# A change to a kernel

A Trainium2 kernel in raw Bass. Each change is traced through the code before it is run; then its result is given, and at the end why.

## The kernel

This version passes the check below. Parts that the changes do not touch are left out, as marked.

~~~python
import concourse.bass as bass
from concourse import mybir
from contextlib import ExitStack
def xattn_moe_kernel(nc, x, ctx, mask, Ws, W, w, b, Wcw, bcw, Wcb, bcb, gate_w, gate_b, w1, b1, w2, b2, out):
    fp32 = mybir.dt.float32
    i32 = mybir.dt.int32
    u32 = mybir.dt.uint32
    f32r = mybir.dt.float32r
    ALU = mybir.AluOpType
    ACT = mybir.ActivationFunctionType
    X = mybir.AxisListType.X
    ds = bass.ds
    P = 128
    B, S, D = x.shape
    T = ctx.shape[1]
    E, _, FF = w1.shape
    DC = D // P
    NI = S // P
    NF = FF // P
    TOK = B * S
    CAP = -(-5 * TOK // (4 * E))
    NS = CAP // P
    assert NS * P == CAP and NF % 8 == 0 and B % 2 == 0
    G = 4
    NG = -(-T // G)
    TP = NG * G
    HB_ = B // 2
    EPS = 1e-5
    NEG = 1e30
    BIG = 1.0e6
    MAGIC = 1597463007.0
    PAY = D + 4
    QF = 2
    NU = NF // QF
    NW = 4
    assert NU % 2 == 0 and NS == NW + 1 and NU >= 4
    buf = nc.dram_tensor("dispatched", (E * CAP, PAY), fp32, kind="Internal").ap()
    out_rows = out.rearrange("b s d -> (b s) d")
    st = ExitStack()
    with st:
        def sb(name, shape, dt=fp32):
            return st.enter_context(nc.sbuf_tensor(name, shape, dt))
        def sem(name):
            return st.enter_context(nc.semaphore(name))
        def phase():
            return st.enter_context(ExitStack())
        def part(stack, name, shape, dt=fp32):
            return stack.enter_context(nc.sbuf_tensor(name, shape, dt))[(slice(None),) * len(shape)]
# ... lines 49 to 53 left out
        ones = sb("ones", [P, P])
        onesel = sb("onesel", [P, G, G])
        wsel = sb("wsel", [P, G, G])
        w_col = sb("w_col", [P, DC])
        b_col = sb("b_col", [P, DC])
        wc_col = sb("wc_col", [P, 2, DC])
# ... lines 60 to 76 left out
        ln_st = sb("ln_st", [P, B, NI, 6])
        ln_mv = sb("ln_mv", [P, B, NI, 2])
        mean_x = sb("mean_x", [P, B, NI])
        var_x = sb("var_x", [P, B, NI])
        rstd_x = sb("rstd_x", [P, B, NI], i32)
        std_x = sb("std_x", [P, B, NI])
        shift_x = sb("shift_x", [P, B, NI])
        rsq_v = sb("rsq_v", [P, B, NI])
        rsq_t = sb("rsq_t", [P, 2, B, NI])
        rstd_2 = sb("rstd_2", [P, 1, NI], i32)
        affine = sb("affine", [P, 6, NI])
        mx = sb("mx", [P, NI])
        nd = sb("nd", [P, 3, NI])
        rden = sb("rden", [P, NI])
        ws_in = sb("ws_in", [P, 2, NI])
        ws = sb("ws", [P, 2, NI])
        lg = sb("lg", [P, NI, E])
        lgd = sb("lgd", [P, NI, E])
        lraw = [sb(f"lraw{k}", [P, 3, NI, E]) for k in (0, 1)]
        counts_in = sb("counts_in", [P, 3, NI, E])
        lge = sb("lge", [P, NI, E])
        eq = sb("eq", [P, NI, E])
        onehot = sb("onehot", [P, NI, E])
        top = sb("top", [P, 2, NI])
        psum_e = sb("psum_e", [P, NI])
        run = sb("run", [P, NI + 1, E])
        cume = sb("cume", [P, 2, NI, E])
        pos = sb("pos", [P, 5, NI])
        out_idx = sb("out_idx", [P, NS], u32)
        load_n = sb("load_n", [1, 3, E])
        tile_edge = sb("tile_edge", [1, E, NS - 1])
        past_tile = sb("past_tile", [1, E, NS - 1])
        attention = phase()
        prelude = phase()
        Ws_sb = part(prelude, "Ws_sb", [P, DC, D])
        ctx_sb = part(prelude, "ctx_sb", [T, B, D])
        W_sb = part(prelude, "W_sb", [P, DC, D])
        perm = part(prelude, "perm", [T, B, T])
        wc_wide = part(prelude, "wc_wide", [P, 2, DC, P])
        ctxT = part(prelude, "ctxT", [P, DC, B, T])
        maskw = part(prelude, "maskw", [T, B, P])
        b1rows = part(prelude, "b1rows", [E * NF, P])
        gw_rows = part(prelude, "gw_rows", [E, D])
        blank = part(prelude, "blank", [P, PAY])
        prelude.close()
        h_ring = part(attention, "h_ring", [P, G, DC, S])
        partial = part(attention, "partial", [P, 2, S])
        rho_rows = part(attention, "rho_rows", [G, S])
        z = part(attention, "z", [P, NI, T])
        pw = part(attention, "pw", [P, 2, NI, T])
        pay = [part(attention, f"pay{k}", [P, NI, PAY]) for k in (0, 1)]
        logit_rows = part(attention, "logit_rows", [E, S])
        W_high = part(attention, "W_high", [P, DC, D], f32r)
        W_low = part(attention, "W_low", [P, DC, D], f32r)
        xn = part(attention, "xn", [P, NI, D])
        xnT_high = part(attention, "xnT_high", [P, DC, S], f32r)
        xnT_low = part(attention, "xnT_low", [P, DC, S], f32r)
        featT = [part(attention, f"featT{k}", [P, DC, S]) for k in (0, 1)]
        txtT = part(attention, "txtT", [P, DC, B, TP])
        bias_row = part(attention, "bias_row", [P, B, T])
        cw_row = part(attention, "cw_row", [P, B, T])
        cb_row = part(attention, "cb_row", [P, B, T])
        x_all = part(attention, "x_all", [P, B, NI, D])
        attention.close()
        experts = phase()
        w1s = [part(experts, f"w1s{k}", [P, DC, QF * P]) for k in (0, 1)]
        w2s = [part(experts, f"w2s{k}", [P, QF, D]) for k in (0, 1)]
        xin = part(experts, "xin", [P, 2, NS, PAY])
        hx = [part(experts, f"hx{k}", [P, D]) for k in (0, 1)]
        y_out = part(experts, "y_out", [P, NS, D])
        b2wide = part(experts, "b2wide", [P, 2, D])
        relu_out = part(experts, "relu_out", [P, QF, CAP])
        xh = part(experts, "xh", [P, 2, DC, CAP], f32r)
        xl = part(experts, "xl", [P, 2, DC, CAP], f32r)
        w1h = [part(experts, f"w1h{k}", [P, DC, QF * P], f32r) for k in (0, 1)]
        w1l = [part(experts, f"w1l{k}", [P, DC, QF * P], f32r) for k in (0, 1)]
        w2h = [part(experts, f"w2h{k}", [P, QF, D], f32r) for k in (0, 1)]
        w2l = [part(experts, f"w2l{k}", [P, QF, D], f32r) for k in (0, 1)]
        hh = [part(experts, f"hh{k}", [P, QF, CAP], f32r) for k in (0, 1)]
        hl = [part(experts, f"hl{k}", [P, QF, CAP], f32r) for k in (0, 1)]
        PS = st.enter_context(nc.psum_tensor("PS", [P, 8, 512], fp32))
        bankA = [PS[:, q, :] for q in (0, 1, 6, 7)]
        bankP = [PS[:, 2, :], PS[:, 3, :]]
        bankR = PS[0:G, 2:4, :]
        bankT = PS[:, 4, :]
        bankL = PS[:, 5, :]
        bankY = PS[:, 0:NS, :]
        bankH = [PS[:, 5, :], PS[:, 6, :]]
        bankH4 = PS[:, 7, :]
        s_const = sem("const_built")
        s_mask = sem("mask_loaded")
        s_ctx = sem("keys_loaded")
        s_Ws = sem("key_projection_loaded")
        s_ldw = sem("small_weights_loaded")
        s_ldW = sem("W_loaded")
        s_x = [sem(f"x_loaded_{n}") for n in range(B)]
        s_blank = sem("slots_blanked")
# ... lines 174 to 186 left out
        s_Wsplit = sem("W_split")
        s_clear = sem("psum_cleared")
        s_afull = sem("bankA_filled")
        s_afree = sem("bankA_read")
        s_h = sem("tanh_ready")
        s_sum = sem("partial_ready")
        s_gch = sem("partial_chain")
        s_hfree = sem("rho_key_done")
        s_rfree = sem("bankR_read")
        s_row = sem("rho_group_transposed")
# ... lines 197 to 246 left out
        def z_half(rows, hf):
            return rows[:, hf * HB_:(hf + 1) * HB_, :].rearrange("p b t -> p (b t)")
        WIDE = NW * P
        HP = QF + 1
        FILLS = [s for p in range(NU // 2 - 1) for s in (p, p + 2)]
        assert sorted(set(FILLS)) == list(range(NS))
        PRE_FILLS = B + 2 + 2 * DC
        EPI_STEPS = 31
        RUN_STEPS = 14
        def wait_apart(engine, semaphore, value):
            value = value if isinstance(value, int) else engine.to_reg(value)
            engine.wait_ge(s_const, 1)
            engine.wait_ge(semaphore, value)
        block = st.enter_context(nc.Block())
        @block.sync
        def _(sp):
            def load_x(n):
                sp.dma_start(x_all[:, n, :, :], x[n].rearrange("(i p) d -> p i d", p=P)).then_inc(s_x[n], 16)
# ... lines 265 to 272 left out
            def load_w1(e, i, k):
                sp.dma_start(w1s[k][:, :, :], w1[ds(e, 1), :, ds(i * QF * P, QF * P)]
                             .rearrange("e (c p) f -> p (e c) f", p=P)).then_inc(s_w1[k], 16)
            def load_w2(e, i, k):
                sp.dma_start(w2s[k][:, :, :], w2[ds(e, 1), ds(i * QF * P, QF * P), :]
                             .rearrange("e (g p) d -> p (e g) d", p=P)).then_inc(s_w2[k], 16)
            def batch(bb, k):
                sp.wait_ge(s_x2, bb + 1)
                sp.dma_start(out[bb].rearrange("(i p) d -> p i d", p=P), pay[k][:, :, 0:D]).then_inc(s_store[k], 16)
# ... lines 282 to 288 left out
            def load_rows(e):
                sp.dma_start(xin[:, ds(e % 2, 1), :, :].rearrange("p k s d -> p (k s) d"),
                             buf[ds(e * CAP, CAP), :].rearrange("(s p) d -> p s d", p=P)).then_inc(s_xin, 16)
                sp.dma_start(b2wide[:, ds(e % 2, 1), :].rearrange("p k d -> p (k d)"),
                             b2[ds(e, 1), :].broadcast_to([P, D])).then_inc(s_b2, 16)
# ... lines 294 to 298 left out
            load_rows(0)
            def expert(e, last):
                def ahead(j, i, k, e_to, i_to, rows=False):
                    sp.wait_ge(s_w1l, j + 1)
                    load_w1(e_to, i_to, k)
                    if rows:
                        sp.wait_ge(s_yr, e * NS + 1)
                        load_rows(e + 1)
                    sp.wait_ge(s_w2l, j + 1)
                    load_w2(e_to, i_to, k)
                ahead(e * NU, 0, 0, e, 2)
                ahead(e * NU + 1, 1, 1, e, 3, rows=not last)
                with sp.Fori(0, NU // 2 - 2) as p:
                    for k in (0, 1):
                        ahead(e * NU + 2 * p + 2 + k, 2 * p + 2 + k, k, e, 2 * p + 4 + k)
                if not last:
                    for k in (0, 1):
                        ahead(e * NU + NU - 2 + k, NU - 2 + k, k, e + 1, k)
            with sp.Fori(0, E - 1) as e:
                expert(e, False)
            expert(E - 1, True)
            for k in (0, 1):
# ... lines 321 to 324 left out
        def _(pool):
            pool.memset(ones[:, :], 1.0).then_inc(s_const, 1)
            pool.memset(ident[:, :], 0.0).then_inc(s_const, 1)
            pool.memset(blank[:, :], 0.0).then_inc(s_const, 1)
            pool.memset(onesel[:, :, :], 0.0).then_inc(s_const, 1)
            pool.memset(txtT[:, :, :, T:TP], 0.0).then_inc(s_const, 1)
            pool.memset(run[:, :, :], 0.0).then_inc(s_const, 1)
# ... lines 332 to 348 left out
            pool.affine_select(out=triu[:, :], in_=ones[:, :], compare_op=ALU.is_ge, fill=0.0,
                               base=0, pattern=[[1, P]], channel_multiplier=-1).then_inc(s_const, 1)
            pool.affine_select(out=onesel[:, :, :], in_=onesel[:, :, :], compare_op=ALU.not_equal, fill=1.0,
                               base=0, pattern=[[1, G], [-1, G]], channel_multiplier=0).then_inc(s_const, 1)
            pool.memset(blank[:, PAY - 1:PAY], BIG).then_inc(s_const, 1)
# ... lines 354 to 363 left out
            def batch(bb, k):
                wait_apart(pool, s_lread, bb + 3)
                step = 0
                def link(ins):
                    nonlocal step
                    step += 1
                    ins.then_inc(s_run, 1)
                    wait_apart(pool, s_run, bb * RUN_STEPS + step)
# ... lines 372 to 394 left out
                for i in range(NI):
                    pool.indirect_dma_start(buf, bass.IndirectOffsetOnAxis(ap=slot_idx[k][:, i:i + 1], axis=0),
                                            pay[k][:, i, :], None, bounds_check=E * CAP - 1,
                                            oob_is_err=False).then_inc(s_scat, 16)
                pool.wait_ge(s_scat, (bb + 1) * NI * 16)
                pool.sem_inc(s_payfree, 1)
# ... lines 401 to 405 left out
            with pool.Fori(0, E) as e:
                for s in range(NS):
                    wait_apart(pool, s_yr, e * NS + s + 2)
                    pool.indirect_dma_start(out_rows, bass.IndirectOffsetOnAxis(ap=out_idx[:, s:s + 1], axis=0),
                                            y_out[:, s, :], None, bounds_check=TOK - 1,
                                            oob_is_err=False).then_inc(s_yo, 16)
                pool.wait_ge(s_yo, (e + 1) * NS * 16)
                pool.sem_inc(s_yfree, 1)
        @block.scalar
        def _(act):
            act.dma_start(gw_rows[:, :], gate_w).then_inc(s_ldw, 16)
            act.dma_start(b1rows[:, :], b1.rearrange("e (f p) -> (e f) p", p=P)).then_inc(s_ldw, 16)
            act.dma_start(w_col[:, :], w.rearrange("(c p) o -> p (c o)", p=P),
                          allow_slow_non_contiguous=True).then_inc(s_ldw, 16)
            act.dma_start(b_col[:, :], b.rearrange("o (c p) -> p (o c)", p=P),
# ... lines 421 to 428 left out
            def x_highs(n):
                for c in range(DC):
                    wait_apart(act, s_afull, n * 2 * DC + c + 1)
                    act.activation(xnT_high[:, c, :], bankA[c], ACT.Copy).then_inc(s_xnhigh, 1)
            def column(tensor, n, i):
                return tensor[:, ds(n, 1), i:i + 1].rearrange("p b i -> p (b i)")
            def normalise(n):
                for i in range(NI):
                    ins = act.activation(xn[:, i, :], x_all[:, ds(n, 1), i, :].rearrange("p b d -> p (b d)"),
                                         ACT.Identity, bias=column(shift_x, n, i),
                                         scale=column(rstd_x.bitcast(fp32), n, i))
                ins.then_inc(s_xn, 1)
            f = 0
            def filled():
                nonlocal f
                f += 1
                act.wait_ge(s_preA, f)
                return bankP[(f - 1) % 2]
            for n in range(B):
                bk = filled()
                act.activation(ctxT[:, :, n, :], bk[:, 0:DC * T].rearrange("p (c t) -> p c t", c=DC),
                               ACT.Copy).then_inc(s_preF, 1)
            for hf in (0, 1):
                bk = filled()
                act.activation(z_half(bias_row, hf), bk[:, 0:HB_ * T], ACT.Copy).then_inc(s_preF, 1)
            act.wait_ge(s_ldW, 16)
            act.activation(W_high[:, :, :], W_sb[:, :, :], ACT.Copy).then_inc(s_Wsplit, 1)
            act.wait_ge(s_ldw, 9 * 16)
            for c in range(DC):
                for hf in (0, 1):
                    bk = filled()
                    act.activation(txtT[:, c, hf * HB_:(hf + 1) * HB_, 0:T],
                                   bk[:, 0:HB_ * T].rearrange("p (b t) -> p b t", b=HB_),
                                   ACT.Identity, bias=b_col[:, c:c + 1]).then_inc(s_preF, 1)
            assert f == PRE_FILLS
# ... lines 464 to 470 left out
            def gate_exp(bb):
                act.wait_ge(s_lgd, bb + 1)
                act.activation(lge[:, :, :], lgd[:, :, :], ACT.Exp).then_inc(s_lge, 1)
            def batch(bb, ib, k, last):
                n = act.value_load(ctl[0:1, 0, ds(bb, 1)], min_val=1, max_val=NG)
                k0 = act.value_load(ctl[0:1, 1, ds(bb, 1)], min_val=0, max_val=B * NG)
                wait_apart(act, s_afree, 2 * DC * (bb + 1))
                with act.Fori(0, n) as g:
                    for t in range(G):
                        wait_apart(act, s_hfree, (k0 + g) * G + t + 1)
                        for c in range(DC):
                            ins = act.activation(h_ring[:, t, c, :], featT[k][:, c, :], ACT.Tanh,
                                                 bias=txtT[:, c, ds(bb, 1), ds(g * G + t, 1)].rearrange("p b t -> p (b t)"))
                        ins.then_inc(s_h, 1)
                if not last:
                    x_highs(bb + 2)
                act.wait_ge(s_zs, bb + 1)
                act.activation(z[:, :, :], z[:, :, :], ACT.Exp).then_inc(s_exp, 1)
                gate_exp(bb)
                if not last:
                    normalise((bb + 3) % B)
                act.wait_ge(s_wsin, bb + 1)
# ... lines 493 to 501 left out
            with act.Fori(0, HB_ - 1) as i:
                for k in (0, 1):
                    batch(2 * i + k, i, k, False)
            for k in (0, 1):
                batch(B - 2 + k, HB_ - 1, k, True)
            gate_exp(B)
            act.wait_ge(s_tiles, 1)
            def w1_high(j, k, n):
                act.wait_ge(s_w1[k], (n + 1) * 16)
                act.wait_ge(s_up, HP * j + HP)
                act.activation(w1h[k][:, :, :], w1s[k][:, :, :], ACT.Copy).then_inc(s_w1h, 1)
            def w2_high(j, k, n):
                act.wait_ge(s_w2[k], (n + 1) * 16)
                act.wait_ge(s_dn, j + 1)
                act.activation(w2h[k][:, :, :], w2s[k][:, :, :], ACT.Copy).then_inc(s_w2h, 1)
            def hidden(j):
                for m in range(HP):
                    act.wait_ge(s_hl, HP * j + m + 1)
                    wait_apart(act, s_up, HP * (j + 2) + m + 1)
                    for f in ([m] if m < QF else range(QF)):
                        src, cols = (bankH[f], slice(0, WIDE)) if m < QF else                             (bankH4[:, f * P:(f + 1) * P], slice(WIDE, CAP))
                        ins = act.activation(relu_out[:, f, cols], src, ACT.Relu, bias=b1T[:, ds(j * QF + f, 1)])
                    ins.then_inc(s_hf, 1)
            def x_high(fill, e, s, bank):
                act.wait_ge(s_xf, fill + 1)
                act.activation(xh[:, ds(e % 2, 1), :, ds(s * P, P)].rearrange("p k c n -> p (k c) n"),
                               bankH[bank].rearrange("p (c n) -> p c n", c=DC), ACT.Copy).then_inc(s_xh, 1)
# ... lines 529 to 531 left out
            def first_turn(e):
                w1_high(e * NU + 1, 1, e * (NU // 2))
                hidden(e * NU)
                w2_high(e * NU, 0, e * (NU // 2))
            def expert(e, last):
                w1_high(e * NU + 2, 0, e * (NU // 2) + 1)
                hidden(e * NU + 1)
                w2_high(e * NU + 1, 1, e * (NU // 2))
                with act.Fori(0, NU // 2 - 2) as p:
# ... lines 541 to 544 left out
                    hidden(j)
                    if not last:
                        x_high(fill, e + 1, p, 0)
                    w2_high(j, 0, n)
                    if not last:
                        x_high(fill + 1, e + 1, p + 2, 1)
                    w1_high(j + 2, 0, n + 1)
# ... lines 552 to 557 left out
                hidden(j)
                if not last:
                    x_high(fill, e + 1, NU // 2 - 2, 0)
                w2_high(j, 0, n)
                if not last:
                    x_high(fill + 1, e + 1, NU // 2, 1)
                    w1_high(j + 2, 0, n + 1)
                hidden(j + 1)
                w2_high(j + 1, 1, n)
                if not last:
                    first_turn(e + 1)
            first_turn(0)
            with act.Fori(0, E - 1) as e:
                expert(e, False)
            expert(E - 1, True)
        @block.vector
        def _(dve):
            def wait(engine, semaphore, value):
                engine.wait_ge(semaphore, value)
            class Chain:
                def __init__(self, semaphore, base):
                    self.semaphore, self.base, self.n = semaphore, base, 0
                def link(self, ins, apart=False):
                    self.n += 1
                    ins.then_inc(self.semaphore, 1)
                    (wait_apart if apart else wait)(dve, self.semaphore, self.base + self.n)
            dve.sem_inc(s_rfree, 1)
            dve.sem_inc(s_hfree, G)
            dve.sem_inc(s_yr, 1)
            dve.sem_inc(s_up, 2 * HP)
            dve.sem_inc(s_hf, HP)
            dve.sem_inc(s_hl, HP)
            dve.sem_inc(s_dn, 2)
            pre = Chain(s_pre, 0)
            dve.wait_ge(s_mask, 16)
            dve.wait_ge(s_const, 17)
# ... lines 594 to 620 left out
            pre.link(dve.memset(bankT, 0.0))
            def rsqrt(chain, y_bits, var, n):
                v, t0, t1 = rsq_v[:, n, :], rsq_t[:, 0, n, :], rsq_t[:, 1, n, :]
                y = y_bits.bitcast(fp32)
                chain.link(dve.tensor_scalar(v, var, EPS, None, ALU.add))
                chain.link(dve.tensor_scalar(y_bits, v.bitcast(i32), -0.5, MAGIC, ALU.mult, ALU.add))
                for _ in range(3):
                    chain.link(dve.tensor_tensor(t0, y, y, ALU.mult))
                    chain.link(dve.scalar_tensor_tensor(t1, t0, -0.5, v, ALU.mult, ALU.mult))
                    chain.link(dve.scalar_tensor_tensor(y, t1, 1.5, y, ALU.add, ALU.mult))
                return y, v
            def moments(chain, batches):
                for n in batches:
                    dve.wait_ge(s_x[n], 16)
                    for i in range(NI):
                        ins = dve.bn_stats(ln_st[:, n, i, :], x_all[:, n, i, :])
                chain.link(ins)
                for n in batches:
                    for i in range(NI):
                        ins = dve.bn_aggr(ln_mv[:, n, i, :], ln_st[:, n, i, :])
                chain.link(ins)
                some = slice(batches[0], batches[-1] + 1)
                dve.tensor_copy(mean_x[:, some, :], ln_mv[:, some, :, 0])
                chain.link(dve.tensor_copy(var_x[:, some, :], ln_mv[:, some, :, 1]))
                y, v = rsqrt(chain, rstd_x[:, some, :], var_x[:, some, :], some)
                dve.scalar_tensor_tensor(shift_x[:, some, :], mean_x[:, some, :], -1.0, y, ALU.mult, ALU.mult)
                chain.link(dve.tensor_tensor(std_x[:, some, :], v, y, ALU.mult))
                dve.sem_inc(s_lnx, 1)
            def one(tensor, n):
                return tensor[:, ds(n, 1), :].rearrange("p b i -> p (b i)")
            def normalise(n):
                for i in range(NI):
                    ins = dve.tensor_scalar(xn[:, i, :], x_all[:, ds(n, 1), i, :].rearrange("p b d -> p (b d)"),
                                            one(mean_x, n)[:, i:i + 1], one(rstd_x.bitcast(fp32), n)[:, i:i + 1],
                                            ALU.subtract, ALU.mult)
                ins.then_inc(s_xn, 1)
            def x_lows(n):
                for c in range(DC):
                    wait_apart(dve, s_xnhigh, n * DC + c + 1)
                    dve.tensor_tensor(xnT_low[:, c, :], bankA[c], xnT_high[:, c, :].bitcast(fp32), ALU.subtract)\
                       .then_inc(s_afree, 1)
            def logit_evac(n):
                wait_apart(dve, s_lprod, n + 1)
                dve.tensor_copy(logit_rows[:, :], bankL[0:E, :]).then_inc(s_lrows, 1)
            def evac_f(n, k, c):
                wait_apart(dve, s_afull, n * 2 * DC + DC + c + 1)
                dve.tensor_copy(featT[k][:, c, :], bankA[c]).then_inc(s_afree, 1)
            def read_raw(n):
                dve.wait_ge(s_lraw, n + 1)
                dve.tensor_copy(lraw[n][:, 0, :, :], rawL).then_inc(s_lread, 1)
            moments(pre, [0])
            normalise(0)
            moments(pre, [1])
            dve.wait_ge(s_Wsplit, 1)
            dve.tensor_tensor(W_low[:, :, :], W_sb[:, :, :], W_high[:, :, :].bitcast(fp32), ALU.subtract)\
               .then_inc(s_Wsplit, 1)
            dve.wait_ge(s_ldw, 9 * 16)
            for m in (0, 1):
                for c in range(DC):
                    dve.tensor_scalar(wc_wide[:, m, c, :], ones[:, :], wc_col[:, m, c:c + 1], None, ALU.mult)
            dve.tensor_scalar(wsel[:, :, :], onesel[:, :, :], w_col[:, 0:1], None, ALU.mult).then_inc(s_wide, 1)
            moments(pre, list(range(2, B - 2)))
            x_lows(0)
            dve.wait_ge(s_afull, DC)
            normalise(1)
            moments(pre, list(range(B - 2, B)))
            dve.wait_ge(s_preF, B + 2)
            pre.link(dve.tensor_scalar(bias_row[:, :, :], bias_row[:, :, :], -1.0, NEG, ALU.add, ALU.mult))
            for c in range(DC):
                evac_f(0, 0, c)
            dve.wait_ge(s_gw, 1)
            gate_psum = bankP[1][:, 0:DC * E].rearrange("p (c e) -> p c e", c=DC)
            pre.link(dve.tensor_copy(gwT_high[:, :, :], gate_psum))
            dve.tensor_tensor(gwT_low[:, :, :], gate_psum, gwT_high[:, :, :].bitcast(fp32), ALU.subtract)\
               .then_inc(s_gwr, 1)
            logit_evac(0)
            read_raw(0)
            x_lows(1)
            logit_evac(1)
            read_raw(1)
            late = 0
            for which in (cw_row, cb_row):
                for hf in (0, 1):
                    late += 1
                    dve.wait_ge(s_preA, PRE_FILLS + late)
                    dve.tensor_copy(z_half(which, hf), bankP[late % 2][:, 0:HB_ * T]).then_inc(s_lateF, 1)
            dve.wait_ge(s_preA, PRE_FILLS + late + 1)
            dve.tensor_copy(b1T[:, :], bankP[(late + 1) % 2][:, 0:E * NF]).then_inc(s_lateF, 1)
            def groups(bb, k, next_features):
                if next_features:
                    for c in range(DC - 1):
                        evac_f(bb + 1, 1 - k, c)
                n = dve.value_load(ctl[0:1, 0, ds(bb, 1)], min_val=1, max_val=NG)
                k0 = dve.value_load(ctl[0:1, 1, ds(bb, 1)], min_val=0, max_val=B * NG)
                if next_features:
                    evac_f(bb + 1, 1 - k, DC - 1)
                with dve.Fori(0, n) as g:
                    kk = k0 + g
                    for t in range(G):
                        dve.wait_ge(s_h, kk * G + t + 1)
                        dve.wait_ge(s_hfree, kk * G + t + 3)
                        chain = Chain(s_gch, kk * 2 * G + 2 * t)
                        part = partial[:, t % 2, :]
                        chain.link(dve.tensor_scalar(part, h_ring[:, t, 1, :], w_col[:, 1:2], None, ALU.mult))
                        chain.link(dve.scalar_tensor_tensor(part, h_ring[:, t, 2, :], w_col[:, 2:3], part,
                                                            ALU.mult, ALU.add))
                        dve.scalar_tensor_tensor(part, h_ring[:, t, 3, :], w_col[:, 3:4], part,
                                                 ALU.mult, ALU.add).then_inc(s_sum, 1)
                        if t == 0:
                            rows(kk + bb, kk)
                rows(k0 + n + bb, k0 + n)
                dve.wait_ge(s_row, k0 + n + bb + 2)
            def rows(copy, kk):
                dve.wait_ge(s_hfree, kk * G + G)
                dve.wait_ge(s_row, copy + 1)
                dve.tensor_copy(rho_rows[:, :], bankR[:, ds((kk + 1) % 2, 1), :].rearrange("p a f -> p (a f)"))\
                   .then_inc(s_rfree, 1)
            def gates_of_experts(bb, k):
                dve.wait_ge(s_lge, bb + 1)
                dve.tensor_reduce(psum_e[:, :], lge[:, :, :], X, ALU.add).then_inc(s_gsum, 1)
                wait_apart(dve, s_gsum, bb + 1)
                dve.reciprocal(pay[k][:, :, D + 2], psum_e[:, :]).then_inc(s_slot, 1)
            def epilogue(bb, ib, k, last):
                ep = Chain(s_ep, bb * EPI_STEPS)
                rT = bankT.rearrange("p (i t) -> p i t", i=NI)[:, :, G:G + T]
                def key_row(r):
                    return r[:, ds(bb, 1), :].broadcast_to([P, NI, T])
                ep.link(dve.tensor_tensor(z[:, :, :], rT, key_row(bias_row), ALU.add))
                ep.link(dve.tensor_reduce(mx[:, :], z[:, :, :], X, ALU.max))
                dve.tensor_tensor(z[:, :, :], z[:, :, :], mx[:, :][:, :, None].broadcast_to([P, NI, T]),
                                  ALU.subtract).then_inc(s_zs, 1)
                if not last:
                    x_lows(bb + 2)
                dve.wait_ge(s_exp, bb + 1)
                dve.tensor_reduce(nd[:, 0, :], z[:, :, :], X, ALU.add)
                ep.link(dve.tensor_tensor(pw[:, 0, :, :], z[:, :, :], key_row(cw_row), ALU.mult))
                ep.link(dve.tensor_tensor(pw[:, 1, :, :], z[:, :, :], key_row(cb_row), ALU.mult))
                dve.reciprocal(rden[:, :], nd[:, 0, :])
                ep.link(dve.tensor_reduce(nd[:, 1:3, :], pw[:, :, :, :], X, ALU.add))
                dve.tensor_tensor(ws_in[:, :, :], nd[:, 1:3, :], rden[:, None, :].broadcast_to([P, 2, NI]),
                                  ALU.mult).then_inc(s_wsin, 1)
                if not last:
                    logit_evac(bb + 2)
                gates_of_experts(bb, 1 - k)
                mean, var = one(mean_x, bb), one(var_x, bb)
                rstd, std = one(rstd_x.bitcast(fp32), bb), one(std_x, bb)
                gate, shift = ws[:, 0, :], ws[:, 1, :]
                scale, offset, tmp, sq, to_h2 = (affine[:, q, :] for q in range(5))
                dve.wait_ge(s_ws, 2 * bb + 2)
                ep.link(dve.tensor_tensor(tmp, gate, rstd, ALU.mult))
                dve.tensor_scalar(scale, tmp, 1.0, None, ALU.add)
                ep.link(dve.tensor_tensor(sq, tmp, mean, ALU.mult))
                ep.link(dve.tensor_tensor(offset, shift, sq, ALU.subtract))
                dve.sem_inc(s_affine, 1)
                dve.wait_ge(s_payfree, bb + 1)
                ep.link(dve.tensor_tensor(sq, scale, scale, ALU.mult))
                dve.tensor_tensor(pay[k][:, :, D], mean, shift, ALU.add)
                ep.link(dve.tensor_tensor(tmp, sq, var, ALU.mult))
                y, _ = rsqrt(ep, rstd_2[:, :, :], tmp[:, None, :], slice(0, 1))
                y = y.rearrange("p b i -> p (b i)")
                dve.tensor_copy(pay[k][:, :, D + 1], y)
                dve.tensor_copy(pay[k][:, :, D + 3], tokid[:, :])
                ep.link(dve.tensor_tensor(to_h2, scale, y, ALU.mult))
                ep.link(dve.tensor_tensor(to_h2, to_h2, std, ALU.mult))
                raw = lraw[k][:, 0, :, :]
                ep.link(dve.tensor_tensor(lg[:, :, :], raw, to_h2[:, :, None].broadcast_to([P, NI, E]), ALU.mult))
                ep.link(dve.tensor_tensor(lg[:, :, :], lg[:, :, :], gb_row[:, None, :].broadcast_to([P, NI, E]), ALU.add))
                ep.link(dve.tensor_reduce(top[:, 0, :], lg[:, :, :], X, ALU.max))
                top_wide = top[:, 0, :][:, :, None].broadcast_to([P, NI, E])
                dve.tensor_tensor(lgd[:, :, :], lg[:, :, :], top_wide, ALU.subtract).then_inc(s_lgd, 1)
                ep.link(dve.tensor_tensor(eq[:, :, :], lg[:, :, :], top_wide, ALU.is_equal))
                ep.link(dve.tensor_tensor(eq[:, :, :], eq[:, :, :], erev[:, None, :].broadcast_to([P, NI, E]), ALU.mult))
                ep.link(dve.tensor_reduce(top[:, 1, :], eq[:, :, :], X, ALU.max))
                dve.wait_ge(s_ready, bb)
                dve.tensor_tensor(onehot[:, :, :], eq[:, :, :], top[:, 1, :][:, :, None].broadcast_to([P, NI, E]),
                                  ALU.is_equal).then_inc(s_oh, 1)
                ep.link(dve.tensor_scalar(pos[:, 3, :], tokid[:, :], float(S), None, ALU.add))
                ep.link(dve.tensor_copy(tokid[:, :], pos[:, 3, :]))
                dve.wait_ge(s_cnt, bb + 1)
                if not last:
                    dve.wait_ge(s_lraw, bb + 3)
                    dve.tensor_copy(lraw[k][:, 0, :, :], rawL)
                dve.tensor_copy(counts_in[:, 1:3, :, :], cntL).then_inc(s_lread, 1)
                assert ep.n == EPI_STEPS, ep.n
            dve.sem_inc(s_row, 1)
            dve.wait_ge(s_blank, 16)
            dve.memset(lgd[:, :, :], 0.0).then_inc(s_lgd, 1)
            with dve.Fori(0, HB_ - 1) as i:
                for k in (0, 1):
                    groups(2 * i + k, k, True)
                    epilogue(2 * i + k, i, k, False)
            for k in (0, 1):
                groups(B - 2 + k, k, k == 0)
                epilogue(B - 2 + k, HB_ - 1, k, True)
            gates_of_experts(B, 1)
            fin = Chain(s_fin, 0)
            dve.wait_ge(s_ready, B)
            fin.link(dve.tensor_copy(load_n[:, 0, :], run[0:1, NI, :]))
            fin.link(dve.tensor_tensor(past_tile[:, :, :], load_n[:, 0, :][:, :, None].broadcast_to([1, E, NS - 1]),
                                       tile_edge[:, :, :], ALU.is_gt))
            fin.link(dve.tensor_reduce(load_n[:, 1, :], past_tile[:, :, :], X, ALU.add))
            dve.tensor_scalar(tiles_ctl[:, :], load_n[:, 1, :], 1.0, None, ALU.add).then_inc(s_tiles, 1)
            dve.memset(PS[:, :, :], 0.0).then_inc(s_clear, 1)
            def rows_of(e):
                return xin[:, ds(e % 2, 1), :, :].rearrange("p k s d -> p (k s) d")
            def w1_low(j, k):
                dve.wait_ge(s_w1h, j + 1)
                dve.tensor_tensor(w1l[k][:, :, :], w1s[k][:, :, :], w1h[k][:, :, :].bitcast(fp32), ALU.subtract)\
                   .then_inc(s_w1l, 1)
            def w2_low(j, k):
                dve.wait_ge(s_w2h, j + 1)
                dve.tensor_tensor(w2l[k][:, :, :], w2s[k][:, :, :], w2h[k][:, :, :].bitcast(fp32), ALU.subtract)\
                   .then_inc(s_w2l, 1)
            def hidden(j, k):
                for m in range(HP):
                    part_of = (slice(None), m, slice(0, WIDE)) if m < QF else (slice(None), slice(None), slice(WIDE, CAP))
                    src, high, low = relu_out[part_of], hh[k][part_of], hl[k][part_of]
                    dve.wait_ge(s_dn, j + 1)
                    dve.wait_ge(s_hf, HP * (j + 1) + m + 1)
                    dve.tensor_copy(high, src).then_inc(s_hh, 1)
                    dve.wait_ge(s_hh, HP * j + m + 1)
                    dve.tensor_tensor(low, src, high.bitcast(fp32), ALU.subtract).then_inc(s_hl, 1)
            def x_rows(fill, e, s, b):
                dve.wait_ge(s_xin, (e + 1) * 16)
                if fill is not None:
                    dve.wait_ge(s_xf, fill - 1)
                rows = rows_of(e)
                tile = lambda a, z: rows[:, ds(s, 1), a:z].rearrange("p s d -> p (s d)")
                dve.tensor_scalar(hx[b][:, :], tile(0, D), tile(D, D + 1), tile(D + 1, D + 2),
                                  ALU.subtract, ALU.mult).then_inc(s_hx, 1)
            def x_low(fill, e, s, bank):
                dve.wait_ge(s_xh, fill + 1)
                cols = [q[:, ds(e % 2, 1), :, ds(s * P, P)].rearrange("p k c n -> p (k c) n") for q in (xh, xl)]
                dve.tensor_tensor(cols[1], bankH[bank].rearrange("p (c n) -> p c n", c=DC), cols[0].bitcast(fp32),
                                  ALU.subtract).then_inc(s_xl, 1)
            def residual(e):
                dve.wait_ge(s_b2, (e + 1) * 16)
                dve.wait_ge(s_yfree, e + 1)
                rows = rows_of(e)
                b2e = b2wide[:, ds(e % 2, 1), :].rearrange("p k d -> p (k d)")
                for s in range(NS):
                    dve.scalar_tensor_tensor(y_out[:, s, :], b2e, rows[:, s, D + 2:D + 3], rows[:, s, 0:D],
                                             ALU.mult, ALU.add)
                dve.tensor_copy(out_idx[:, :], rows[:, :, D + 3]).then_inc(s_u, 1)
            def finish(e):
                rows = rows_of(e)
                dve.wait_ge(s_u, e + 1)
                dve.wait_ge(s_dn, (e + 1) * NU + 2)
                for s in range(NS):
                    dve.scalar_tensor_tensor(y_out[:, s, :], bankY[:, s, :], rows[:, s, D + 2:D + 3], y_out[:, s, :],
                                             ALU.mult, ALU.add).then_inc(s_yr, 1)
            def first_turn(e):
                w1_low(e * NU + 1, 1)
                hidden(e * NU, 0)
                w2_low(e * NU, 0)
            def expert(e, last):
                def pair(j, fill, p, tail):
                    w1_low(j + 1, 1)
                    if not last:
                        x_rows(fill, e + 1, p, 0)
                        x_rows(fill + 1, e + 1, p + 2, 1)
                    hidden(j, 0)
                    if not last:
                        x_low(fill, e + 1, p, 0)
                    w2_low(j, 0)
                    if not last:
                        x_low(fill + 1, e + 1, p + 2, 1)
                    if not (last and tail):
                        w1_low(j + 2, 0)
                    hidden(j + 1, 1)
# ... lines 891 to 894 left out
                with dve.Fori(0, NU // 2 - 2) as p:
                    pair(e * NU + 2 * p + 2, (e + 1) * len(FILLS) + 2 * p, p, False)
                pair(e * NU + NU - 2, (e + 2) * len(FILLS) - 2, NU // 2 - 2, True)
                residual(e)
                if not last:
                    first_turn(e + 1)
                finish(e)
# ... lines 902 to 908 left out
            with dve.Fori(0, E - 1) as e:
                expert(e, False)
            expert(E - 1, True)
        @block.tensor
        def _(pe):
# ... lines 914 to 917 left out
            def transposed(n):
                pe.wait_ge(s_xn, n + 1)
                for c in range(DC):
                    if not (isinstance(n, int) and n == 0):
                        wait_apart(pe, s_afree, n * 2 * DC - DC + c + 1)
                    for i in range(NI):
                        ins = pe.transpose(bankA[c][:, i * P:(i + 1) * P], xn[:, i, c * P:(c + 1) * P], ident[:, :])
                    ins.then_inc(s_afull, 1)
            def logit_products(n):
                if not (isinstance(n, int) and n == 0):
                    pe.wait_ge(s_lread, n)
                wait_apart(pe, s_xnhigh, n * DC + DC)
                for m, (gt, xt) in enumerate(((gwT_high, xnT_high), (gwT_low, xnT_high), (gwT_high, xnT_low))):
                    if m == 2:
                        wait_apart(pe, s_afree, n * 2 * DC + DC)
                    for c in range(DC):
                        ins = pe.matmul(bankL[0:E, :], gt[:, c, :], xt[:, c, :],
                                        start=(m == 0 and c == 0), stop=(m == 2 and c == DC - 1))
                ins.then_inc(s_lprod, 1)
            def raw_logits(n):
                wait_apart(pe, s_lrows, n + 1)
                for i in range(NI):
                    ins = pe.matmul(bankL[:, i * E:(i + 1) * E], logit_rows[:, i * P:(i + 1) * P],
                                    ident[0:E, 0:E], start=True, stop=True)
                ins.then_inc(s_lraw, 1)
            def project(n, chunks):
                wait_apart(pe, s_afree, n * 2 * DC + DC)
                for c2 in chunks:
                    for m, (wt, xt) in enumerate(((W_high, xnT_high), (W_low, xnT_high), (W_high, xnT_low))):
                        for c in range(DC):
                            ins = pe.matmul(bankA[c2], wt[:, c, c2 * P:(c2 + 1) * P], xt[:, c, :],
                                            start=(m == 0 and c == 0), stop=(m == 2 and c == DC - 1))
                    ins.then_inc(s_afull, 1)
# ... lines 951 to 953 left out
            def bank():
                nonlocal f
                f += 1
                if f > 2:
                    pe.wait_ge(s_preF, f - 2)
                return bankP[(f - 1) % 2]
            for n in range(B):
                bk = bank()
                for c in range(DC):
                    ins = pe.matmul(bk[:, c * T:(c + 1) * T], ctx_sb[:, n, c * P:(c + 1) * P], perm[:, n, :],
                                    start=True, stop=True)
                ins.then_inc(s_preA, 1)
            for hf in (0, 1):
                bk = bank()
                for n in range(HB_):
                    ins = pe.matmul(bk[:, n * T:(n + 1) * T], maskw[:, hf * HB_ + n, :], perm[:, hf * HB_ + n, :],
                                    start=True, stop=True)
                ins.then_inc(s_preA, 1)
            def keys(c, hf):
                return ctxT[:, c, hf * HB_:(hf + 1) * HB_, :].rearrange("p b t -> p (b t)")
            pe.wait_ge(s_preF, B)
            pe.wait_ge(s_Ws, 16)
            for c2 in range(DC):
                for hf in (0, 1):
                    bk = bank()
                    for c in range(DC):
                        ins = pe.matmul(bk[:, 0:HB_ * T], Ws_sb[:, c, c2 * P:(c2 + 1) * P], keys(c, hf),
                                        start=(c == 0), stop=(c == DC - 1))
                    ins.then_inc(s_preA, 1)
            assert f == PRE_FILLS
            transposed(0)
            pe.wait_ge(s_Wsplit, 2)
            project(0, range(DC))
            pe.wait_ge(s_ldw, 9 * 16)
            pe.wait_ge(s_preF, PRE_FILLS)
            for c in range(DC):
                ins = pe.transpose(bankP[1][:, c * E:(c + 1) * E], gw_rows[:, c * P:(c + 1) * P], ident[0:E, 0:E])
            ins.then_inc(s_gw, 1)
            pe.wait_ge(s_gwr, 1)
            logit_products(0)
            raw_logits(0)
            transposed(1)
            logit_products(1)
            project(1, range(DC - 1))
            raw_logits(1)
            pe.wait_ge(s_wide, 1)
            late = 0
            for m in (0, 1):
                for hf in (0, 1):
                    late += 1
                    if late > 2:
                        pe.wait_ge(s_lateF, late - 2)
                    for c in range(DC):
                        ins = pe.matmul(bankP[late % 2][:, 0:HB_ * T], wc_wide[:, m, c, :], keys(c, hf),
                                        start=(c == 0), stop=(c == DC - 1))
                    ins.then_inc(s_preA, 1)
            pe.wait_ge(s_lateF, late - 1)
            pe.transpose(bankP[(late + 1) % 2][:, 0:E * NF], b1rows[:, :], ident[:, :]).then_inc(s_preA, 1)
            pe.wait_ge(s_lateF, late + 1)
            pe.wait_ge(s_ctl, 1)
            def tokens_first(copy, g):
                wait_apart(pe, s_rfree, copy + 2)
                for i in range(NI):
                    ins = pe.matmul(bankT[:, ds(g * G + i * P, G)], rho_rows[:, i * P:(i + 1) * P],
                                    ident[0:G, 0:G], start=True, stop=True)
                ins.then_inc(s_row, 1)
            def batch(bb, k, last, next_features=True):
                if next_features:
                    project(bb + 1, [DC - 1])
                n = pe.value_load(ctl[0:1, 0, ds(bb, 1)], min_val=1, max_val=NG)
                k0 = pe.value_load(ctl[0:1, 1, ds(bb, 1)], min_val=0, max_val=B * NG)
                with pe.Fori(0, n) as g:
                    kk = k0 + g
                    pe.wait_ge(s_rfree, kk + bb + 1)
                    bk = bankR[:, ds(kk % 2, 1), :].rearrange("p a f -> p (a f)")
                    for t in range(G):
                        wait_apart(pe, s_h, kk * G + t + 1)
                        pe.matmul(bk, wsel[:, t, :], h_ring[:, t, 0, :], start=(t == 0), stop=False)
                        wait_apart(pe, s_sum, kk * G + t + 1)
                        pe.matmul(bk, onesel[:, t, :], partial[:, t % 2, :], start=False,
                                  stop=(t == G - 1)).then_inc(s_hfree, 1)
                        if t == 0:
                            tokens_first(kk + bb, g)
                tokens_first(k0 + n + bb, n)
                if not last:
                    transposed(bb + 2)
                    logit_products(bb + 2)
                    project(bb + 2, range(DC - 1))
                    raw_logits(bb + 2)
                pe.wait_ge(s_oh, bb + 1)
                pe.wait_ge(s_lread, bb + 2)
                oh = onehot[:, :, :].rearrange("p i e -> p (i e)")
                pe.matmul(bankL[:, NI * E:2 * NI * E], triu[:, :], oh, start=True, stop=True)
                pe.matmul(bankL[:, 2 * NI * E:3 * NI * E], ones[:, :], oh, start=True, stop=True).then_inc(s_cnt, 1)
            with pe.Fori(0, HB_ - 1) as i:
                for k in (0, 1):
                    batch(2 * i + k, k, False)
            for k in (0, 1):
                batch(B - 2 + k, k, True, next_features=(k == 0))
            pe.wait_ge(s_tiles, 1)
            pe.wait_ge(s_clear, 1)
            def by_tiles(n, emit):
                with pe.If(n < NW):
                    emit(NW - 1)
                with pe.Else():
                    with pe.If(n < NS):
                        emit(NW)
                    with pe.Else():
                        emit(NS)
            def fill(n, b, j=None):
                pe.wait_ge(s_hx, n + 1)
                if j is None:
                    if n > 1:
                        pe.wait_ge(s_xl, n - 1)
                else:
                    pe.wait_ge(s_hf, HP * (j + 1) + b + 1)
                for c in range(DC):
                    ins = pe.transpose(bankH[b][:, c * P:(c + 1) * P], hx[b][:, c * P:(c + 1) * P], ident[:, :])
                ins.then_inc(s_xf, 1)
            def up(e, j, k, n, fills):
                pe.wait_ge(s_w1l, j + 1)
                pe.wait_ge(s_xl, fills)
                pe.wait_ge(s_hf, HP * (j + 1))
                def product(dst, f, a, z):
                    for c in range(DC):
                        for m, (wt, xt) in enumerate(((w1h, xh), (w1h, xl), (w1l, xh))):
                            ins = pe.matmul(dst, wt[k][:, c, f * P:(f + 1) * P],
                                            xt[:, ds(e % 2, 1), c, a:z].rearrange("p k n -> p (k n)"),
                                            start=(c == 0 and m == 0), stop=(c == DC - 1 and m == 2))
                    return ins
                def emit(tiles):
                    wide = min(tiles, NW) * P
                    for f in range(QF):
                        product(bankH[f][:, 0:wide], f, 0, wide).then_inc(s_up, 1)
                    if tiles > NW:
                        for f in range(QF):
                            ins = product(bankH4[:, f * P:(f + 1) * P], f, WIDE, CAP)
                        ins.then_inc(s_up, 1)
                    else:
                        pe.matmul(bankH4[:, 0:P], w1h[k][:, 0, 0:P],
                                  xh[:, ds(e % 2, 1), 0, WIDE:CAP].rearrange("p k n -> p (k n)"),
                                  start=True, stop=True).then_inc(s_up, 1)
                by_tiles(n, emit)
            def down(j, k, n, first=False, between=None):
                pe.wait_ge(s_w2l, j + 1)
                pe.wait_ge(s_hl, HP * (j + 2))
                def emit(tiles):
                    for f in range(QF):
                        if f == QF - 1 and between is not None:
                            between()
                        for s in range(tiles):
                            for m, (ht, wt) in enumerate(((hh, w2h), (hh, w2l), (hl, w2h))):
                                ins = pe.matmul(bankY[:, s, :], ht[k][:, f, s * P:(s + 1) * P], wt[k][:, f, :],
                                                start=(first and f == 0 and m == 0), stop=True,
                                                skip_group_check=True)
                    ins.then_inc(s_dn, 1)
                by_tiles(n, emit)
            def expert(e, last):
                n = pe.value_load(tiles_ctl[0:1, ds(e, 1)], min_val=1, max_val=NS)
                base = (e + 1) * len(FILLS)
# ... lines 1114 to 1116 left out
                def pair(j, b):
                    up(e, j, 0, n, b)
                    if not last:
                        fill(b, 0, j)
                    down(j - 1, 1, n, between=None if last else lambda: fill(b + 1, 1, j))
                    up(e, j + 1, 1, n, base if last else b + 2)
                    down(j, 0, n)
                with pe.Fori(0, NU // 2 - 1) as p:
                    pair(e * NU + 2 * p + 2, base if last else base + 2 * p)
                if not last:
                    n_next = pe.value_load(tiles_ctl[0:1, ds(e + 1, 1)], min_val=1, max_val=NS)
                    up(e + 1, (e + 1) * NU, 0, n_next, base + len(FILLS))
# ... lines 1129 to 1133 left out
            with pe.Fori(0, E - 1) as e:
                expert(e, False)
            expert(E - 1, True)
_INS = ['x', 'ctx_1024', 'mask_BxS2_ik0', 'L0_xattn_Ws', 'L0_xattn_W', 'L0_xattn_w', 'L0_xattn_b', 'L0_xattn_Wcw',
        'L0_xattn_bcw', 'L0_xattn_Wcb', 'L0_xattn_bcb', 'L0_ffn_gate_w', 'L0_ffn_gate_b', 'L0_ffn_w1', 'L0_ffn_b1',
        'L0_ffn_w2', 'L0_ffn_b2']
def kernel(**inputs):
# ... lines 1141 to 1143 left out
    from concourse.bass_utils import run_bass_kernel_spmd as _run
    nc = _bacc.Bacc("TRN2", target_bir_lowering=False, num_devices=1)
    arrays, args = {}, []
    for name in _INS:
        a = _np.ascontiguousarray(inputs[name])
        arrays[f"in_{name}_dram"] = a
        args.append(nc.dram_tensor(f"in_{name}_dram", a.shape, _mybir.dt.from_np(a.dtype), kind="ExternalInput").ap())
    shape = inputs['x'].shape
    out = nc.dram_tensor("out_0_dram", shape, _mybir.dt.float32, kind="ExternalOutput").ap()
# ... lines 1153 to 1156 left out
~~~

## The check

Each version is built for the chip and then run in the instruction-level simulator with its race detector on. The run must end, and the outputs must be finite and agree with the reference within bounds. A version can fail by a data race, a semaphore race, a deadlock, NaN or inf, wrong values, a read of memory that it has not written, or a refusal by the build. The simulator fills memory that was never written with NaN and refuses most reads of bytes that still belong to an earlier tile.

## Change 1, to the kernel above

~~~diff
--- before.py
+++ after.py
@@ -120,7 +120,6 @@
         blank = part(prelude, "blank", [P, PAY])
         prelude.close()
         h_ring = part(attention, "h_ring", [P, G, DC, S])
-        partial = part(attention, "partial", [P, 2, S])
         rho_rows = part(attention, "rho_rows", [G, S])
         z = part(attention, "z", [P, NI, T])
         pw = part(attention, "pw", [P, 2, NI, T])
@@ -716,15 +715,14 @@
                     evac_f(bb + 1, 1 - k, DC - 1)
                 with dve.Fori(0, n) as g:
                     kk = k0 + g
-                    for t in range(G):
-                        dve.wait_ge(s_h, kk * G + t + 1)
-                        dve.wait_ge(s_hfree, kk * G + t + 3)
-                        chain = Chain(s_gch, kk * 2 * G + 2 * t)
-                        part = partial[:, t % 2, :]
-                        chain.link(dve.tensor_scalar(part, h_ring[:, t, 1, :], w_col[:, 1:2], None, ALU.mult))
-                        chain.link(dve.scalar_tensor_tensor(part, h_ring[:, t, 2, :], w_col[:, 2:3], part,
+                    for t in range(0, G, 2):
+                        dve.wait_ge(s_h, kk * G + t + 2)
+                        chain = Chain(s_gch, kk * G + t)
+                        part = h_ring[:, t:t + 2, 1, :]
+                        chain.link(dve.tensor_scalar(part, part, w_col[:, 1:2], None, ALU.mult))
+                        chain.link(dve.scalar_tensor_tensor(part, h_ring[:, t:t + 2, 2, :], w_col[:, 2:3], part,
                                                             ALU.mult, ALU.add))
-                        dve.scalar_tensor_tensor(part, h_ring[:, t, 3, :], w_col[:, 3:4], part,
+                        dve.scalar_tensor_tensor(part, h_ring[:, t:t + 2, 3, :], w_col[:, 3:4], part,
                                                  ALU.mult, ALU.add).then_inc(s_sum, 1)
                         if t == 0:
                             rows(kk + bb, kk)
@@ -1026,12 +1024,14 @@
                     kk = k0 + g
                     pe.wait_ge(s_rfree, kk + bb + 1)
                     bk = bankR[:, ds(kk % 2, 1), :].rearrange("p a f -> p (a f)")
-                    for t in range(G):
-                        wait_apart(pe, s_h, kk * G + t + 1)
-                        pe.matmul(bk, wsel[:, t, :], h_ring[:, t, 0, :], start=(t == 0), stop=False)
-                        wait_apart(pe, s_sum, kk * G + t + 1)
-                        pe.matmul(bk, onesel[:, t, :], partial[:, t % 2, :], start=False,
-                                  stop=(t == G - 1)).then_inc(s_hfree, 1)
+                    for t in range(0, G, 2):
+                        for u in (t, t + 1):
+                            wait_apart(pe, s_h, kk * G + u + 1)
+                            pe.matmul(bk, wsel[:, u, :], h_ring[:, u, 0, :], start=(u == 0), stop=False)
+                        wait_apart(pe, s_sum, kk * (G // 2) + t // 2 + 1)
+                        for u in (t, t + 1):
+                            pe.matmul(bk, onesel[:, u, :], h_ring[:, u, 1, :], start=False,
+                                      stop=(u == G - 1)).then_inc(s_hfree, 1)
                         if t == 0:
                             tokens_first(kk + bb, g)
                 tokens_first(k0 + n + bb, n)
~~~

### Trace

1. The diff by hunk.
 - Allocation: `partial` ([P, 2, S]) leaves the `attention` stack, so every later tensor of that stack (`rho_rows`, `z`, `pw`, `pay`, `logit_rows`, `W_high`, ...) starts lower.
 - Vector `groups`: slots go in pairs. `part` is now `h_ring[:, t:t + 2, 1, :]`, the `s_hfree` wait at `kk * G + t + 3` goes, the `s_gch` base is `kk * G + t`, and `s_sum` rises once per pair.
 - Tensor `batch`: two `wsel` matmuls, one `s_sum` wait at `kk * (G // 2) + t // 2 + 1`, then two `onesel` matmuls reading `h_ring[:, u, 1, :]`, each raising `s_hfree`.

2. Sizes. `w_col[:, 3:4]` and the four entries of `bankA` give DC = 4 and D = 512. `bankR` rows give S = 512, NI = 4. `NS == NW + 1` gives CAP = 640, so 5·512·B/(4E) rounds to 640 and B = E. `FILLS` covers 0..4, so NU = 8 and NF = 16. `b1rows` has E·NF partitions, so E ≤ 8. `moments` over `range(2, B - 2)` needs B ≥ 6. B = 8 is the natural value; T is not printed, at most 124.

3. Semaphore counts. For kk = 0, t = 0, the chain waits `s_gch` at 1 and 2; for t = 2, at 3 and 4. Group 1 starts at 4 and ends at 8, and kk = 5 ends at 24. Two links for each of two pairs make G per group, which matches. `s_sum` is 1 and 2 in group 0, 3 and 4 in group 1, against Tensor waits of kk·2 + 1 and kk·2 + 2. They match.

4. Does the in-place sum overwrite something ScalarE or TensorE still needs? Vector waits `s_h` at kk·4 + t + 2, so both slots hold all four tanh chunks. ScalarE rewrites slot t only after `s_hfree` reaches kk·4 + t + 1. With the initial 4, that is the `onesel` matmul of the same slot one group earlier. That matmul follows `s_sum`, raised by the last Vector instruction reading chunks 2 and 3. The Trainium skill's TensorE page says matmuls complete in program order, so the earlier `wsel` read of chunk 0 is done too. The dropped `s_hfree` wait protected `partial`, whose role the ring's own release now covers.

5. Could TensorE's read of `h_ring[:, 1, 0, :]` meet Vector's write to `h_ring[:, 0:2, 1, :]`? Chunks 0 and 1 are disjoint bytes, though the strided span encloses the other. `relu_out` already has Vector reading a strided tail while ScalarE can write another slot inside its span, so such interleaving is no conflict by itself.

6. Operands and PSUM. All Vector operands are [P, 2, 512] fp32 in SBUF with equal shapes. Input and output coincide exactly, as with `bias_row`. In `bk`, only u = 0 has start, then `wsel` 1, `onesel` 0, `onesel` 1, `wsel` 2, 3, `onesel` 2, 3 accumulate. `tokens_first` writes bank 4 between, another bank, so it clears nothing there.

7. Deadlock. Vector at t = 0 needs two tanh slots, which need last group's releases. `rows` then needs `s_hfree` at kk·4 + 4, the end of group kk − 1. Tensor's `tokens_first` needs that `rows`. No cycle appears.

8. The moved addresses. `prelude.close()` frees the prelude before `attention` allocates, so both start at the same base. For B = 8, prelude offsets in bytes: `Ws_sb` 0, `ctx_sb` 8192, `W_sb` 24576, `perm` 32768, `wc_wide` 32768 + 32T, `ctxT` after 4096 more, `maskw` after 128T more, `b1rows`, `gw_rows`. `blank` occupies [43520 + 160T, 45584 + 160T).
 The old attention stack had `h_ring` 32768, `partial` 4096, `rho_rows` 2048, `z` and `pw` 48T, the two `pay` 16512, `logit_rows` 2048. So old `logit_rows` began at about 55424 + 48T and `W_high` at about 57472 + 48T. The new starts are about 51328 + 48T and 53376 + 48T.

9. Does the shift bring early writes onto live prelude bytes? Take T = 77 as a trial. `blank` is [55840, 57904). Old `logit_rows` was about [59120, 61168), with `W_high` above it: both clear. Only `pay[1]`, about [50864, 59120), lay on `blank`. New `logit_rows` is about [55024, 57072) and new `W_high` is about [57072, 65264). Both now overlap `blank`.
 In general, `logit_rows` meets `blank` for T from 52 to 87 and `W_high` meets it from T = 70. The old `W_high` was clear up to T = 106.

10. Who orders those writes after the use of `blank`? `blank` is filled by Pool and is evidently the source that fills `buf`, ending in `s_blank`. The issuing lines are left out. The printed wait is `dve.wait_ge(s_blank, 16)`, placed just before `dve.memset(lgd...)`, after the whole Vector prelude. It covers the later `pay` writes.
 ScalarE writes `W_high` after `act.wait_ge(s_ldW, 16)` and its `s_preA` fills; neither implies `s_blank`. Vector writes `logit_rows` in `logit_evac(0)` and `logit_evac(1)`, both before the `s_blank` wait. The source is read by a DMA covering 5120 rows of 2064 bytes, about 10.5 MB; at the Trainium skill's roughly 360 GB/s from HBM per core, that is tens of microseconds. Nothing printed orders it against these writes.

11. Other shifted overlaps. `rho_rows`, `z`, `pw` lie over `perm`, `wc_wide`, `ctxT`, but are first written after Vector has waited for `s_preA` at `PRE_FILLS + late + 1`, past Tensor's prelude reads. `gw_rows` is read by a transpose before `s_gw`, which Vector waits for before `logit_evac(0)`. Some of the expert buffers' waits are left out.

12. Weighing. The paired arithmetic, counts and ring release hold. The fault forecast is the unordered write of `logit_rows` or `W_high` over `blank` while its DMA reads it, a data race. It rests on B = 8, on T above about 51, and on no unseen `s_blank` wait earlier on ScalarE or Vector. With a short T, or B = 6, the change would hold.

Verdict before the run: it fails with a data race (chance of passing: 35 in 100).

### Result

The version failed with a data race.

~~~text
RaceCondition: Single-core race (core 0)
READ(blank) without proper synchronization with prior op WRITE(W_high) which is Activation instruction #20, but this READ is only synchronized with Activation instructions through #0. The current op is SDMA packets on SWDGE queue 0 (qPoolDynamic) engines 0,1,2,3,4,5,6,7,8,9,10,11,12,13,14,15 (#0 on engine 0).
Prior Instruction I-651 : ACT Activation wait:S[W_loaded]>=16 out=[dt.float32r@W_high_set:[[2048, 128], [1, 2048]]] in=[dt.float32@W_sb_set:[[2048, 128], [1, 2048]], 0, 1, 0] func=ActivationFunctionType.Copy  update:S[W_split]++1
Current Instruction I-347 :  PL DMACopy wait:S[x_loaded_7]>=16 out=[dt.float32@dispatched_set:[[516, 128], [66048, 40], [1, 516]]] in=[dt.float32@blank_set:[[516, 128], [0, 40], [1, 516]]] queue=qPoolDynamic mode=Copy oob_is_err=True cce_op=AluOpType.bypass single_packet=False ant_dge_precooked=False  update:S[slots_blanked]+=16
~~~

## Trying a fix

Steps 9 and 10 found this: I-651 is ScalarE's copy into `W_high`, waiting only for `s_ldW`; I-347 is Pool's DMA still reading `blank`. Its 40 repeats over 128 rows give 5120, so `s_blank` must precede any overlay. `logit_rows` has the same exposure.

~~~diff
--- before.py
+++ after.py
@@ -125,4 +125,5 @@
         pw = part(attention, "pw", [P, 2, NI, T])
         pay = [part(attention, f"pay{k}", [P, NI, PAY]) for k in (0, 1)]
+        featT1 = part(attention, "featT1", [P, DC, S])
         logit_rows = part(attention, "logit_rows", [E, S])
         W_high = part(attention, "W_high", [P, DC, D], f32r)
@@ -131,5 +132,5 @@
         xnT_high = part(attention, "xnT_high", [P, DC, S], f32r)
         xnT_low = part(attention, "xnT_low", [P, DC, S], f32r)
-        featT = [part(attention, f"featT{k}", [P, DC, S]) for k in (0, 1)]
+        featT = [part(attention, "featT0", [P, DC, S]), featT1]
         txtT = part(attention, "txtT", [P, DC, B, TP])
         bias_row = part(attention, "bias_row", [P, B, T])
~~~

`featT1` takes 8192 bytes before `logit_rows`, so `logit_rows` and `W_high` start 4096 bytes above their old places, clear of `blank`. Its first write is in `groups`, after Vector's `s_blank` wait and the prelude reads. The stack total does not grow, and `partial` stays removed. The risk is a second fault in the paired `h_ring` traffic, or in expert loads with waits on left-out lines, some of which now lie over other attention tensors; both look ordered, so passing is likely. Chance of passing: 88 in 100.

The patched version passed the check.

The run confirms a clean check, not safety on a chip, where the patched version was not run. Moving addresses cures the fault with no wait added and nothing given up. `logit_rows`, now at about 59520 + 48T, clears `blank` up to T = 124. Two phrases overreach: "still reading" (the message puts the write first) and "waiting only for `s_ldW`" (the `filled()` waits precede it). "The same exposure" for `logit_rows` holds only for T from 52 to 87.

## Why change 1 failed

Tensors of two stacks that share a base need either disjoint bytes or an ordering, direct or through other waits, between the last use of the old tensor and the first write of the new one. The rule comes from the message and the code's layout. Before the change the address alone protected `W_high`; no wait did.

On a chip. The engines run independently, as the Trainium skill states, so the copy can land before or during the DMA. An overlapping `W_high` covers `blank`'s last column, the `BIG` token id that marks an empty slot for the bounds check, so `out` rows could be overwritten (not run).

The trace in hindsight. Steps 8 to 10 decided it: the shared base, the recomputed offsets, and the missing `s_blank` wait before `W_high` is written. One detail in step 11 is false: with `partial` gone, `rho_rows`, `z` and `pw` end at about 34816 + 48T and `ctxT` starts at 36864 + 32T, so they would reach it only from T = 129, above step 2's limit of 124; they lie over `perm` and `wc_wide` alone. Its argument from the waits is not harmed.

Step 2's B = 8 was an inference and step 10's source of the fill rested on left-out lines; the message confirms both, and that T is at least 70. The unseen early wait on ScalarE that step 12 allowed for does not exist.

Step 9's second overlap, `logit_rows`, is likely in the failing version but no message names it. In the patched version it is absent for each T that step 2 allows.

To carry over. When a change deletes, resizes or moves a buffer in a stack that reuses addresses of a closed one, recompute which old tensors each shifted tensor now covers. For each overlap, find what orders the last use of the old bytes, DMA accesses included, before the first new write.
